# A change to a kernel

A Trainium2 kernel in raw Bass. Each change is traced through the code before it is run; then its result is given, and at the end why.

## The inputs

From the reference program:

~~~python
kernel_name = 'mk_seq_preln_d4_jaxref_r8_a78c78'
~~~

The reference program's inputs, by name, type and shape:

~~~text
L0_attn_x: float32 [16, 256, 128]
L0_attn_Wq: float32 [128, 1024]
L0_attn_Wk: float32 [128, 1024]
L0_attn_Wv: float32 [128, 1024]
L0_attn_Wg: float32 [128, 1024]
L0_attn_Wo: float32 [1024, 128]
L0_attn_w1: float32 [128, 342]
L0_attn_w2: float32 [128, 342]
L0_attn_w3: float32 [342, 128]
L0_attn_g_attn: float32 [128]
L0_attn_g_ffn: float32 [128]
L0_ffn_weight: float32 [128, 128]
L0_ffn_bias: float32 [128]
L1_attn_Wq: float32 [128, 128]
L1_attn_bq: float32 [128]
L1_attn_Wk: float32 [128, 128]
L1_attn_bk: float32 [128]
L1_attn_Wv: float32 [128, 128]
L1_attn_bv: float32 [128]
L1_attn_Wo: float32 [128, 128]
L1_attn_bo: float32 [128]
L1_ffn_wg: float32 [128, 8]
L1_ffn_w1: float32 [8, 128, 512]
L1_ffn_b1: float32 [8, 512]
L1_ffn_w2: float32 [8, 512, 128]
L1_ffn_b2: float32 [8, 128]
L2_attn_Wq: float32 [128, 128]
L2_attn_Wk: float32 [128, 128]
L2_attn_Wv: float32 [128, 128]
L2_attn_Wo: float32 [128, 128]
L2_ffn_ln1_g: float32 [128]
L2_ffn_ln1_b: float32 [128]
L2_ffn_w1: float32 [512, 128]
L2_ffn_b1: float32 [512]
L2_ffn_ln2_g: float32 [512]
L2_ffn_ln2_b: float32 [512]
L2_ffn_w2: float32 [128, 512]
L2_ffn_b2: float32 [128]
L3_attn_ln_gamma: float32 [128]
L3_attn_ln_beta: float32 [128]
L3_attn_W_in: float32 [128, 512]
L3_attn_b_in: float32 [512]
L3_attn_conv_w: float32 [4, 256]
L3_attn_conv_b: float32 [256]
L3_attn_W_x: float32 [256, 96]
L3_attn_W_dt: float32 [64, 256]
L3_attn_b_dt: float32 [256]
L3_attn_A_log: float32 [256, 16]
L3_attn_D: float32 [256]
L3_attn_W_out: float32 [256, 128]
L3_attn_b_out: float32 [128]
L3_ffn_router_w: float32 [128, 8]
L3_ffn_router_b: float32 [8]
L3_ffn_w1: float32 [8, 128, 512]
L3_ffn_b1: float32 [8, 512]
L3_ffn_w2: float32 [8, 512, 128]
L3_ffn_b2: float32 [8, 128]
L3_ffn_ln_g: float32 [128]
L3_ffn_ln_b: float32 [128]
~~~

## The kernel

This version passes the check below. Parts that the changes do not touch are left out, as marked.

~~~python
from contextlib import ExitStack
import concourse.bass as bass
import numpy as np
from concourse import mybir
F32 = mybir.dt.float32
BF16 = mybir.dt.bfloat16
I32 = mybir.dt.int32
ALU = mybir.AluOpType
ACT = mybir.ActivationFunctionType
AXX = mybir.AxisListType.X
ds = bass.ds
P = 128
SEQ = 256
NSEQ = 16
# ... lines 15 to 62 left out
    after, upto = np.where(u > t, 1.0, 0.0), np.where(u <= t, 1.0, 0.0)
# ... lines 64 to 90 left out
def load(nc, g):
    g.loaded = nc.alloc_semaphore("loaded")
    sig = Signals(nc, "load")
    sb = Space(nc, "load")
# ... lines 95 to 98 left out
    with nc.Block() as block:
# ... lines 100 to 104 left out
        def _(pool):
            pool.memset(g.ident[:, :], 0.0).then_inc(made, 1)
# ... lines 107 to 123 left out
    def __init__(self, g, sb, sig, eps2=None):
# ... lines 125 to 157 left out
class Finish:
    def __init__(self, g, sb, sig, n=2):
# ... lines 160 to 163 left out
    def vector(self, dve, u, i, s, x_ready):
        g = self.g
        wait_apart(dve, g, x_ready, i + 1)
# ... lines 167 to 175 left out
def gla(nc, g):
    sb, sig = Space(nc, "gla"), Signals(nc, "gla")
    pb = g.pb
    QK, PREP, EX, SC, OB = pb[0], (pb[1], pb[7]), pb[2:4], pb[4:6], pb[6]
    R = range(2)
# ... lines 181 to 186 left out
    sq = sb("sq", [P, 512])
# ... lines 188 to 230 left out
        before = ORDER[i]
# ... lines 232 to 275 left out
    def act_item(act, s, k, item):
# ... lines 277 to 280 left out
        if kind == "h":
            act.wait_ge(h_psum, s + 1)
            act.activation(hT[k][:, :], PB[:, 0:256], ACT.Copy).then_inc(h_ready, 1)
        if kind == "z":
            act.wait_ge(z_ready, s * 4 + (c + 1))
            act.activation(chunk_out(az, c), chunk_out(az, c), ACT.Exp, scale=-1.0).then_inc(ze_ready, 1)
        if kind == "k" or kind == "q":
            psum, done, summed = (k_psum, ksq_ready, kss_ready) if kind == "k" else (q_psum, qsq_ready, qss_ready)
            act.wait_ge(psum, s * 4 + (c + 1))
            if c:
                act.wait_ge(summed, s * 4 + c)
            elif kind == "q":
                act.wait_ge(kss_ready, s * 4 + 4)
            act.activation(sq[:, :], PB[:, :], ACT.Square).then_inc(done, 1)
# ... lines 295 to 297 left out
        if kind == "r":
            act.wait_ge(r_psum, s + 1)
            act.activation(rqT[k][0:64, :], PB[0:64, 0:256], ACT.Copy).then_inc(rqT_ready, 1)
    def dve_item(dve, s, k, item):
# ... lines 302 to 305 left out
        if kind == "z":
# ... lines 307 to 309 left out
            dve.scalar_tensor_tensor(out=chunk_out(az, c), in0=chunk_out(lna[k], c), scalar=-2.0, in1=PB[:, :],
                                     op0=ALU.mult, op1=ALU.add).then_inc(z_ready, 1)
        if kind == "k" or kind == "q":
            done, summed = (ksq_ready, kss_ready) if kind == "k" else (qsq_ready, qss_ready)
            dve.wait_ge(done, s * 4 + (c + 1))
            dve.tensor_reduce(ss[:, int(kind == "k"), c // 2, (c % 2) * 8:(c % 2 + 1) * 8],
                              sq[:, :].rearrange("p (h d) -> p h d", d=DK), AXX, ALU.add).then_inc(summed, 1)
# ... lines 317 to 392 left out
    def act_cross(act, s, hp):
        act.wait_ge(sc_ready, at(s, hp))
        act.activation(s0[hp % 2][:, :, P:2 * P], halves(SC[0][:, 256:512]), ACT.Copy).then_inc(cr_ready, 1)
# ... lines 396 to 428 left out
    def whole(project, one_back, two_back, item, tokens=None):
# ... lines 430 to 444 left out
    def start_of(item, tokens=None):
# ... lines 446 to 462 left out
    with nc.Block() as block:
# ... lines 464 to 469 left out
        def _(dve):
# ... lines 471 to 474 left out
            dve.tensor_tensor(heads[:, :], g.ident[:, 0:16], g.ident[:, 16:32], ALU.add).then_inc(headed, 1)
            dve.wait_ge(headed, 1)
            dve.tensor_tensor(heads[:, :], heads[:, :], g.ident[:, 32:48], ALU.add).then_inc(headed, 1)
# ... lines 478 to 491 left out
        def _(pool):
# ... lines 493 to 499 left out
            def scales(s):
                for j, out, summed, bounded, done in ((1, rnk[:, :, :], kss_ready, kmax_ready, rnk_ready),
                                                      (0, rnq[:, :, :], qss_ready, qmax_ready, rnq_ready)):
                    wait_apart(pool, g, summed, s * 4 + 4)
# ... lines 504 to 538 left out
def swiglu(nc, g):
    sb, sig = Space(nc, "ffn"), Signals(nc, "ffn")
    U = range(2)
# ... lines 542 to 554 left out
    hT_psum, hT_ready, ab_psum, e_ready, e1_ready, sig_ready, as_ready, m_ready, o_psum, z_ready, x_ready = (
# ... lines 556 to 558 left out
    B = [g.pb[4 * u + 1] for u in U]
    C = [g.pb[4 * u + 2] for u in U]
    T = [g.pb[4 * u + 3] for u in U]
    with nc.Block() as block:
# ... lines 563 to 568 left out
        def _(dve):
# ... lines 570 to 572 left out
            def tokens(i):
                for u in U:
                    for h in range(2):
                        ins = dve.bn_stats(st[u][:, h, :], g.y[:, ds(i * (4 * P) + (2 * u + h) * P, P)])
                    ins.then_inc(st_ready[u], 1)
                for u in U:
                    wait_apart(dve, g, st_ready[u], i + 1)
                    for h in range(2):
                        ins = dve.bn_aggr(mv[u][:, h, :], st[u][:, h, :])
                    ins.then_inc(mv_ready[u], 1)
                for u in U:
                    dve.wait_ge(mv_ready[u], i + 1)
                    dve.tensor_tensor(ms[u][:, :], mv[u][:, :, 0], mv[u][:, :, 0], ALU.mult).then_inc(m2_ready[u], 1)
                for u in U:
                    dve.wait_ge(m2_ready[u], i + 1)
                    dve.scalar_tensor_tensor(out=ms[u][:, :], in0=ms[u][:, :], scalar=1e-6, in1=mv[u][:, :, 1],
                                             op0=ALU.add, op1=ALU.add).then_inc(ms_ready[u], 1)
                for u in U:
                    if not isinstance(i, int):
                        dve.wait_ge(hT_psum[u], i)
                    dve.wait_ge(rr_ready[u], i + 1)
                    for h in range(2):
                        ins = dve.tensor_scalar(hn[u][:, h, :], g.y[:, ds(i * (4 * P) + (2 * u + h) * P, P)],
                                                rr[u][:, h:h + 1], None, ALU.mult)
                    ins.then_inc(hn_ready[u], 1)
            def gated(i):
                for u in U:
                    dve.wait_ge(sig_ready[u], i + 1)
                    dve.tensor_tensor(m[u][:, 0:2, :], e[u][:, 0:2, :], halves(A[u][0:FW, :]), ALU.mult)
                    dve.tensor_tensor(m[u][:, 2, :], e[u][:, 2, :], B[u][0:FW, 0:256], ALU.mult)\
                        .then_inc(as_ready[u], 1)
                for u in U:
                    dve.wait_ge(as_ready[u], i + 1)
                    dve.tensor_tensor(m[u][:, 0:2, :], m[u][:, 0:2, :], halves(C[u][0:FW, :]), ALU.mult)
                    dve.tensor_tensor(m[u][:, 2, :], m[u][:, 2, :], B[u][0:FW, 256:512], ALU.mult)\
                        .then_inc(m_ready[u], 1)
            def added(i):
                for u in U:
                    s = i * 2 + u
                    dve.wait_ge(o_psum[u], i + 1)
                    dve.tensor_tensor(z[u][:, :], T[u][:, 256:512], g.y[:, seq_cols(s)], ALU.add)\
                        .then_inc(z_ready[u], 1)
                    dve.wait_ge(z_ready[u], i + 1)
                    dve.tensor_tensor(g.x[:, seq_cols(s)], z[u][:, :], g.x[:, seq_cols(s)], ALU.add)\
                        .then_inc(x_ready[u], 1)
                for u in U:
                    fin.vector(dve, u, i, i * 2 + u, x_ready[u])
            tokens(0)
            with dve.Fori(0, NSEQ // 2 - 1) as i:
                tokens(i + 1)
                gated(i)
                added(i)
            gated(NSEQ // 2 - 1)
            added(NSEQ // 2 - 1)
        @block.gpsimd
        def _(pool):
            with pool.Fori(0, NSEQ // 2) as i:
# ... lines 630 to 634 left out
        def _(act):
            def tokens(i):
                for u in U:
                    act.wait_ge(hT_psum[u], i + 1)
                    act.activation(hT[u][:, :], T[u][:, 0:256], ACT.Copy).then_inc(hT_ready[u], 1)
            def gates(i, more):
                for u in U:
                    act.wait_ge(ab_psum[u], i + 1)
                    act.activation(e[u][:, 0:2, :], halves(A[u][0:FW, :]), ACT.Exp, scale=-1.0)
                    act.activation(e[u][:, 2, :], B[u][0:FW, 0:256], ACT.Exp, scale=-1.0).then_inc(e_ready[u], 1)
                if more:
                    tokens(i + 1)
# ... lines 647 to 652 left out
            tokens(0)
            with act.Fori(0, NSEQ // 2 - 1) as i:
# ... lines 655 to 657 left out
        def _(pe):
            pe.wait_ge(prep, 2)
            def tokens(i):
                for u in U:
                    pe.wait_ge(hn_ready[u], i + 1)
                    if not isinstance(i, int):
                        pe.wait_ge(x_ready[u], i - 1)
                    for h in range(2):
                        ins = pe.transpose(T[u][:, h * P:(h + 1) * P], hn[u][:, h, :], g.ident[:, :])
                    ins.then_inc(hT_psum[u], 1)
            def projected(i):
                for u in U:
                    pe.wait_ge(hT_ready[u], i + 1)
                    for w, outs in ((g.w1, (A[u][0:FW, 0:256], A[u][0:FW, 256:512], B[u][0:FW, 0:256])),
                                    (g.w2, (C[u][0:FW, 0:256], C[u][0:FW, 256:512], B[u][0:FW, 256:512]))):
# ... lines 673 to 675 left out
            def result(i, more=True):
                for u in U:
                    pe.wait_ge(m_ready[u], i + 1)
                    if more:
# ... lines 680 to 685 left out
            tokens(0)
            projected(0)
            tokens(1)
            result(0)
            with pe.Fori(1, NSEQ // 2 - 1) as i:
                projected(i)
                tokens(i + 1)
# ... lines 693 to 713 left out
        ins = dve.tensor_scalar(out[:, h, :], g.x[:, ds(s * (2 * P) + h * P, P)], mean_of(g, s * 2 + h),
                                scale_of(scale, s * 2 + h), ALU.subtract, ALU.mult)
    return ins
MX_STEPS = 12
def mx_quantise(chain, x, y, amax, sc, z, r, t, n):
# ... lines 719 to 724 left out
    chain.step(lambda u: dve.tensor_reduce(amax[u][:, :], blocks(x[u]), AXX, ALU.max, apply_absolute_value=True))
# ... lines 726 to 751 left out
def mx_linear(nc, g):
    sb, sig = Space(nc, "mx"), Signals(nc, "mx")
    U = range(2)
    norm = Norm(g, sb, sig)
    fin = Finish(g, sb, sig)
    xn = [sb(f"xn{u}", [P, 2, P]) for u in U]
# ... lines 758 to 763 left out
    xT = [sb(f"xT{u}", [P, SEQ]) for u in U]
    wT = sb("wT", [P, P])
    wq_steps, wT_psum, wT_ready = sig("wq"), sig("wTp"), sig("wT")
    steps, xd_ready, xT_psum, xT_ready, o_psum, x_ready = (
        sig("steps", 2), sig("xd", 2), sig("xTp", 2), sig("xT", 2), sig("op", 2), sig("x", 2))
    T = [g.pb[2 * u] for u in U]
    O = [g.pb[2 * u + 1] for u in U]
    with nc.Block() as block:
        @block.vector
        def _(dve):
            norm.vector(dve)
            ch = Chain(dve, [wq_steps], 0, MX_STEPS + 2, items=(0,))
            w = [g.mx_w[:, :]]
            mx_quantise(ch, w, [y[0]], [amax[0][:, 0:4]], [sc[0][:, 0:4]], z, r, t, 4)()
            ch.close()
# ... lines 779 to 789 stand in the diff
                    dve.tensor_tensor(g.x[:, seq_cols(s)], O[u][:, 0:256], g.x[:, seq_cols(s)], ALU.add)\
# ... lines 791 to 796 stand in the diff
        @block.scalar
        def _(act):
            with act.Fori(0, NSEQ // 2) as i:
                for u in U:
                    act.wait_ge(xT_psum[u], i + 1)
                    act.activation(xT[u][:, :], T[u][:, 0:256], ACT.Copy).then_inc(xT_ready[u], 1)
        @block.tensor
        def _(pe):
# ... lines 805 to 823 stand in the diff
    sb, sig = Space(nc, "ca"), Signals(nc, "ca")
    U = range(2)
    norm = Norm(g, sb, sig)
    fin = Finish(g, sb, sig)
    QS = float(P) ** -0.5
    bqs = sb("bqs", [P, 1])
    xn = [sb(f"xn{u}", [P, 2, P]) for u in U]
    xT = [sb(f"xT{u}", [P, SEQ]) for u in U]
# ... lines 832 to 842 left out
    names = ["xn", "xTp", "xT", "qkp", "vp", "qk", "v", "sp", "sm", "mx", "nmx", "p", "rinv", "pTp", "pT", "cp",
             "cT", "op", "z", "x"]
    (xn_ready, xT_psum, xT_ready, qk_psum, v_psum, qk_ready, v_ready, s_psum, sm_ready, mx_ready, nmx_ready,
     p_ready, rinv_ready, pT_psum, pT_ready, c_psum, cT_ready, o_psum, z_ready, x_ready) = [sig(n, 2) for n in names]
    B = [[g.pb[4 * u + j] for j in range(4)] for u in U]
    with nc.Block() as block:
        @block.vector
# ... lines 850 to 858 stand in the diff
                for u in U:
                    dve.wait_ge(s_psum[u], i + 1)
                    dve.tensor_tensor(sm[u][:, :], B[u][3][:, 0:384], g.causal[:, :], ALU.add)\
                        .then_inc(sm_ready[u], 1)
                for u in U:
                    dve.wait_ge(sm_ready[u], i + 1)
                    dve.tensor_reduce(mx[u][:, 0:1], sm[u][:, 0:P], AXX, ALU.max)
                    dve.tensor_reduce(mx[u][:, 1:2], sm[u][:, P:3 * P], AXX, ALU.max).then_inc(mx_ready[u], 1)
# ... lines 867 to 872 stand in the diff
                for u in U:
                    dve.wait_ge(c_psum[u], i + 1)
                    dve.tensor_copy(cT[u][:, :], B[u][1][:, 0:256]).then_inc(cT_ready[u], 1)
                for u in U:
# ... lines 877 to 879 left out
                    for h in range(2):
                        ins = dve.scalar_tensor_tensor(out=z[u][:, h * P:(h + 1) * P],
                                                       in0=B[u][2][:, h * P:(h + 1) * P],
                                                       scalar=rinv[u][:, h:h + 1], in1=g.l1_bo[:, :],
                                                       op0=ALU.mult, op1=ALU.add)
                    ins.then_inc(z_ready[u], 1)
                    dve.wait_ge(z_ready[u], i + 1)
                    dve.tensor_tensor(g.x[:, seq_cols(s)], z[u][:, :], g.x[:, seq_cols(s)], ALU.add)\
# ... lines 888 to 903 stand in the diff
                    act.activation(k[u][:, :], B[u][1][:, 256:512], ACT.Identity, bias=g.l1_bk[:, 0:1])\
                        .then_inc(qk_ready[u], 1)
                for u in U:
                    act.wait_ge(nmx_ready[u], i + 1)
                    act.activation(sm[u][:, 0:P], sm[u][:, 0:P], ACT.Exp, bias=mx[u][:, 0:1],
                                   accum_out=sums[u][:, 0:1])
                    act.activation(sm[u][:, P:3 * P], sm[u][:, P:3 * P], ACT.Exp, bias=mx[u][:, 1:2],
                                   accum_out=sums[u][:, 1:2]).then_inc(p_ready[u], 1)
# ... lines 912 to 930 stand in the diff
                        ins = pe.matmul(o, g.ones[0:1, :], g.l1_bv[:, :], start=False, stop=True)
                    ins.then_inc(v_psum[u], 1)
                for u in U:
                    pe.wait_ge(qk_ready[u], i + 1)
                    pe.matmul(B[u][3][:, 0:P], q[u][:, 0:P], k[u][:, 0:P], start=True, stop=True)
                    pe.matmul(B[u][3][:, P:3 * P], q[u][:, P:2 * P], k[u][:, :], start=True, stop=True)\
                        .then_inc(s_psum[u], 1)
                for u in U:
                    pe.wait_ge(p_ready[u], i + 1)
# ... lines 940 to 945 stand in the diff
                    pe.matmul(B[u][1][:, 0:P], v[u][:, 0:P], pT[u][:, 0:P], start=True, stop=True)
                    pe.matmul(B[u][1][:, P:2 * P], v[u][:, 0:P], pT[u][:, P:2 * P], start=True, stop=False)
                    pe.matmul(B[u][1][:, P:2 * P], v[u][:, P:2 * P], pT[u][:, 2 * P:3 * P], start=False, stop=True)\
                        .then_inc(c_psum[u], 1)
                for u in U:
                    pe.wait_ge(cT_ready[u], i + 1)
                    for h in range(2):
# ... lines 953 to 958 stand in the diff
HC = HID // P
GT = 4
NGROUP = NTILE // GT
CAP1 = 2 * ((NTILE * P + E_N - 1) // E_N)
CAP3 = int(NTILE * P * 1.5 / E_N)
def router(nc, g, name, w, bias, by_weight):
    sb, sig = Space(nc, name), Signals(nc, name)
    U = range(2)
    norm = Norm(g, sb, sig)
    xn = [sb(f"xn{u}", [P, 2, P]) for u in U]
    xT = [sb(f"xT{u}", [P, SEQ]) for u in U]
    lg = sb("lg", [P, NTILE * E_N])
    xn_ready, xT_psum, xT_ready, kept, lg_psum, lg_ready = (
        sig("xn", 2), sig("xTp", 2), sig("xT", 2), sig("kept", 2), sig("lgp", 2), sig("lg", 2))
# ... lines 973 to 982 left out
    hits, ones = sb("hits", [P, E_N], BF16), sb("ones", [P, P], BF16)
# ... lines 984 to 992 left out
    with nc.Block() as block:
        @block.vector
        def _(dve):
            norm.vector(dve)
            with dve.Fori(0, NSEQ // 2) as i:
                for u in U:
                    normalised(dve, g, xn[u], i * 2 + u, g.rs).then_inc(xn_ready[u], 1)
# ... lines 1000 to 1013 left out
            step(dve.tensor_reduce(m[:, :], lg3, AXX, ALU.max))
            step(dve.tensor_tensor(pr[:, :, :], lg3, per_tile(m), ALU.subtract))
            dve.wait_ge(exp_ready, 1)
            step(dve.tensor_reduce(s1[:, :], pr[:, :, :], AXX, ALU.add))
            step(dve.reciprocal(s1[:, :], s1[:, :]))
            step(dve.tensor_tensor(pr[:, :, :], pr[:, :, :], per_tile(s1), ALU.mult))
            for oh, top in ((oh1, p1), (oh2, p2)):
                step(dve.tensor_reduce(top[:, :], pr[:, :, :], AXX, ALU.max))
                step(dve.tensor_tensor(tmp[:, :, :], pr[:, :, :], per_tile(top), ALU.is_equal))
                step(dve.tensor_tensor(tmp[:, :, :], tmp[:, :, :], per_expert(g.expert_order[:, :]), ALU.mult))
                step(dve.tensor_reduce(m[:, :], tmp[:, :, :], AXX, ALU.max))
# ... lines 1025 to 1032 left out
            if by_weight:
# ... lines 1034 to 1039 left out
                step(dve.tensor_copy(ones[:, :], g.ones[:, :]))
                base = n[0]
                with dve.Fori(0, BITS) as b:
# ... lines 1043 to 1049 left out
                    with nc.allow_low_precision(reason="counts up to 32 are exact in bf16"):
                        dve.tensor_reduce(hits[:, :], hit[:, :, :].rearrange("p t e -> p e t"), AXX, ALU.add)\
# ... lines 1052 to 1097 left out
        def _(pool):
            norm.gpsimd(pool)
            with pool.Fori(0, NSEQ // 2) as i:
                for u in U:
                    pool.wait_ge(xT_ready[u], i + 1)
                    pool.tensor_copy(g.xT[:, seq_cols(i * 2 + u)], xT[u][:, :]).then_inc(kept[u], 1)
        @block.scalar
        def _(act):
            with act.Fori(0, NSEQ // 2) as i:
                for u in U:
                    act.wait_ge(xT_psum[u], i + 1)
                    act.activation(xT[u][:, :], T[u][:, 0:256], ACT.Copy).then_inc(xT_ready[u], 1)
# ... lines 1110 to 1115 left out
        def _(pe):
            with pe.Fori(0, NSEQ // 2) as i:
                for u in U:
                    pe.wait_ge(xn_ready[u], i + 1)
                    for h in range(2):
                        ins = pe.transpose(T[u][:, h * P:(h + 1) * P], xn[u][:, h, :], g.ident[:, :])
                    ins.then_inc(xT_psum[u], 1)
                for u in U:
                    pe.wait_ge(xT_ready[u], i + 1)
                    for h in range(2):
                        o = L[u][:, h * E_N:(h + 1) * E_N]
                        ins = pe.matmul(o, xT[u][:, h * P:(h + 1) * P], w[:, :], start=True, stop=bias is None)
                        if bias is not None:
                            ins = pe.matmul(o, g.ones[0:1, :], bias[:, :], start=False, stop=True)
                    ins.then_inc(lg_psum[u], 1)
            if by_weight:
                with pe.Fori(0, BITS) as b:
                    pe.wait_ge(hit_ready, b + 1)
                    pe.matmul(cnt_bank[:, 0:E_N], ones[:, :], hits[:, :], start=True, stop=True)\
                        .then_inc(cnt_psum, 1)
            pe.wait_ge(oh_ready, 1)
            for k in range(2):
# ... lines 1138 to 1141 left out
                pe.matmul(tot_bank[:, 0:256], g.ones[:, :], flat(oh), start=True, stop=True).then_inc(cum_psum, 1)
    sb.close()
    sig.close()
def experts(nc, g, name, w1, b1, w2, b2, last):
    sb, sig = Space(nc, name), Signals(nc, name)
# ... lines 1147 to 1159 left out
    y_psum, sum_ready, x_ready, st_ready, mv_ready, ve_ready, rs_ready, ln_ready = (
# ... lines 1161 to 1164 left out
    with nc.Block() as block:
        @block.gpsimd
        def _(pool):
            if not last:
                return
            with pool.Fori(0, NGROUP) as i:
# ... lines 1171 to 1173 left out
        def _(act):
            with act.Fori(0, NGROUP) as i:
                for e in range(E_N):
# ... lines 1177 to 1182 left out
                    if e == 2:
                        act.wait_ge(cT_psum, i + 1)
                        act.activation(cT[:, :], CB[0:E_N, :], ACT.Copy).then_inc(cT_ready, 1)
        @block.tensor
        def _(pe):
            with pe.Fori(0, NGROUP) as i:
                for e in range(E_N + 1):
                    if e < E_N:
                        for c in range(HC):
                            if e:
                                pe.wait_ge(h_ready[c], at(i, e - 1))
                            pe.matmul(H[c][:, :], w1[:, e, c * P:(c + 1) * P], g.xT[:, ds(i * GW, GW)], start=True, stop=True)\
                                .then_inc(h_psum[c], 1)
                    if e == 2:
                        pe.wait_ge(cg_ready, i + 1)
                        for t in range(GT):
                            ins = pe.transpose(CB[0:E_N, t * P:(t + 1) * P], cg[:, t * E_N:(t + 1) * E_N],
                                               g.ident[:, :])
# ... lines 1201 to 1219 left out
        def _(dve):
            dve.memset(free[:, :], 0.0).then_inc(y_free, 2)
            with dve.Fori(0, NGROUP) as i:
# ... lines 1223 to 1252 left out
                if not last:
                    dve.tensor_copy(g.mv[:, ds(i * (GT * 2), GT * 2)], mv[:, :, :].rearrange("p t k -> p (t k)"))
                    dve.tensor_copy(g.x[:, cols], flat).then_inc(x_ready, 1)
                    dve.wait_ge(x_ready, i + 1)
# ... lines 1257 to 1287 left out
def rope_attention(nc, g):
    sb, sig = Space(nc, "ra"), Signals(nc, "ra")
# ... lines 1290 to 1292 left out
    R = range(2)
    base, sel = sb("base", [P, 6, P]), sb("sel", [P, 6, RP, P], BF16)
    max_of, identb = sb("max_of", [P, RP], BF16), sb("identb", [P, P], BF16)
    xn, xT = sb("xn", [P, 2, P]), sb("xT", [P, SEQ])
# ... lines 1297 to 1316 left out
     o_psum, x_ready) = [sig(n) for n in names]
    def first(s):
        return isinstance(s, int) and s == 0
    def dve_prepare(dve, s, k, step):
        if step == 0:
            normalised(dve, g, xn, s, g.rs).then_inc(xn_ready, 1)
# ... lines 1323 to 1356 left out
    def act_prepare(act, s, k, step):
        if step == 0:
            act.wait_ge(xT_psum, s + 1)
            act.activation(xT[:, :], PR[0][:, 0:256], ACT.Copy).then_inc(xT_ready, 1)
        if step == 1:
            act.wait_ge(v_psum, s + 1)
            act.activation(v[k][:, :, :, 0:HD], PR[0][:, 256:512].rearrange("p (a h d) -> p a h d", a=2, h=RH),
                           ACT.Copy).then_inc(v_ready, 1)
# ... lines 1365 to 1386 left out
    def pe_prepare(pe, s, k, step):
        if step == 0:
            pe.wait_ge(xn_ready, s + 1)
            for h in range(2):
                ins = pe.transpose(PR[0][:, h * P:(h + 1) * P], xn[:, h, :], g.ident[:, :])
            ins.then_inc(xT_psum, 1)
        if step == 1:
            pe.wait_ge(xT_ready, s + 1)
            for j, w in enumerate((g.l2_Wq, g.l2_Wk)):
                ins = pe.matmul(PR[1][:, j * 256:(j + 1) * 256], w[:, :], xT[:, :], start=True, stop=True)
            ins.then_inc(qk_psum, 1)
            for h in range(2):
                ins = pe.matmul(PR[0][:, 256 + h * P:256 + (h + 1) * P], xT[:, h * P:(h + 1) * P], g.l2_Wv[:, :],
# ... lines 1400 to 1446 left out
    def pe_finish(pe, s, step):
        if step == 1:
            pe.wait_ge(cs0_ready, s + 1)
            pe.wait_ge(cs1_ready, s + 1)
            for t in range(2):
                for a in range(4):
                    ins = pe.transpose(PR[2 + t][:, a * P:(a + 1) * P], cs[:, a, t * P:(t + 1) * P], g.ident[:, :])
            ins.then_inc(ct_psum, 1)
        if step == 2:
            pe.wait_ge(cn_ready, s + 1)
            for t in range(2):
                ins = pe.transpose(PR[2][:, t * P:(t + 1) * P], cn[:, t, :], g.ident[:, :])
# ... lines 1459 to 1465 left out
    def act_finish(act, s, step):
        if step == 0:
            act.wait_ge(c_psum, s * RP + RP)
            act.activation(cs[:, 0:2, :], halves(CT[0][:, :]), ACT.Copy).then_inc(cs0_ready, 1)
        if step == 2:
            act.wait_ge(cnT_psum, s + 1)
            act.activation(cT[:, :], PR[2][:, 0:256], ACT.Copy).then_inc(cnT_ready, 1)
    def dve_finish(dve, s, step):
# ... lines 1474 to 1487 left out
        if step == 3:
            dve.wait_ge(o_psum, s + 1)
            dve.tensor_tensor(g.x[:, seq_cols(s)], PR[3][:, 0:256], g.x[:, seq_cols(s)], ALU.add)\
                .then_inc(x_ready, 1)
            fin.vector(dve, 0, s, s, x_ready)
    def turns(eng, start, body, end):
        start(eng)
        body(eng, 0, 0, 1)
        with eng.Fori(0, NSEQ // 2 - 1) as i:
# ... lines 1497 to 1500 left out
    def pe_maxima_of(pe, s, k, step, which):
        if 3 <= step < 7:
            if step == 3 and which[0] == 0 and not first(s):
                pe.wait_ge(x_ready, s - 1)
# ... lines 1505 to 1513 left out
    def pe_body(pe, s, k, nxt):
        for step in range(RP):
# ... lines 1516 to 1520 left out
            if front:
                pe.wait_ge(q_ready, nxt * 4 + (step - 2))
                pe.wait_ge(k_ready, nxt * 4 + (step - 2))
                if step == 3 and not first(s):
                    pe.wait_ge(x_ready, s)
# ... lines 1526 to 1567 left out
    with nc.Block() as block:
# ... lines 1569 to 1576 left out
        def _(dve):
# ... lines 1578 to 1582 left out
            dve.tensor_copy(identb[:, :], g.ident[:, :])
# ... lines 1584 to 1609 left out
def ternary_mlp(nc, g):
    sb, sig = Space(nc, "tm"), Signals(nc, "tm")
    U = range(2)
    norm = Norm(g, sb, sig, eps2=1e-5)
    fin = Finish(g, sb, sig)
    C4 = HID // P
    W2 = P + 1
# ... lines 1617 to 1621 left out
    w2g = sb("w2g", [P, C4, W2])
    shift = sb("shift", [P, C4, P])
    b1 = sb("b1", [P, C4])
    wsum, b2 = sb("wsum", [P, P]), sb("b2", [P, P])
    xn = [sb(f"xn{u}", [P, 2, P]) for u in U]
# ... lines 1627 to 1632 stand in the diff
    z = [sb(f"z{u}", [P, 2, P]) for u in U]
    prep, sum_psum, w_ready, fold_psum = sig("prep"), sig("sump"), sig("w"), sig("foldp")
    names = ["xn", "xTp", "xT", "hp", "a", "a2", "op", "nm", "m2", "ve", "r", "z", "z2", "x"]
    (xn_ready, xT_psum, xT_ready, h_psum, a_ready, a2_ready, o_psum, nm_ready, m2_ready, ve_ready, r_ready,
     z_ready, z2_ready, x_ready) = [sig(n, 2) for n in names]
    B = [[g.pb[4 * u + j] for j in range(4)] for u in U]
    with nc.Block() as block:
        @block.vector
        def _(dve):
# ... lines 1642 to 1648 left out
            dve.tensor_reduce(part[:, 0:1], w1, AXX, ALU.add, apply_absolute_value=True)
            step(dve.tensor_reduce(part[:, 1:2], w2, AXX, ALU.add, apply_absolute_value=True))
# ... lines 1651 to 1660 left out
            for c in range(C4):
                dve.tensor_scalar(shift[:, c, :], g.ones[:, :], g.l2_s2[:, c:c + 1], None, ALU.mult)
                dve.tensor_scalar(w2g[:, c, 0:P], g.l2_w2[:, c, :], g.l2_g2[:, c:c + 1], None, ALU.mult)
            step(dve.memset(w2g[:, :, P:W2], 1.0))
            dve.tensor_copy(scale[:, :], unit[:, :]).then_inc(w_ready, 1)
            dve.wait_ge(fold_psum, 1)
# ... lines 1667 to 1675 stand in the diff
                    dve.tensor_scalar(nm[u][:, :], o[:, :, P], -1.0 / HID, None, ALU.mult).then_inc(nm_ready[u], 1)
                    dve.wait_ge(nm_ready[u], i + 1)
                    dve.tensor_tensor(m2[u][:, :], nm[u][:, :], nm[u][:, :], ALU.mult).then_inc(m2_ready[u], 1)
                    dve.wait_ge(m2_ready[u], i * 2 + 1)
# ... lines 1680 to 1686 left out
                    ins.then_inc(z_ready[u], 1)
                for u in U:
                    s = i * 2 + u
                    dve.wait_ge(r_ready[u], i + 1)
                    dve.wait_ge(z_ready[u], i + 1)
                    for h in range(2):
                        ins = dve.scalar_tensor_tensor(out=z[u][:, h, :], in0=z[u][:, h, :], scalar=r[u][:, h:h + 1],
                                                       in1=b2[:, :], op0=ALU.mult, op1=ALU.add)
                    ins.then_inc(z2_ready[u], 1)
                    dve.wait_ge(z2_ready[u], i + 1)
                    dve.tensor_tensor(g.x[:, seq_cols(s)], z[u][:, :, :].rearrange("p a d -> p (a d)"),
# ... lines 1698 to 1703 stand in the diff
            with pool.Fori(0, NSEQ // 2) as i:
                for u in U:
                    pool.wait_ge(ve_ready[u], i + 1)
# ... lines 1707 to 1724 stand in the diff
            pe.matmul(g.pb[7][:, 0:2], g.ones[:, :], part[:, :], start=True, stop=True).then_inc(sum_psum, 1)
            pe.wait_ge(w_ready, 1)
            for c in range(C4):
                pe.matmul(g.pb[7][:, c:c + 1], g.l2_w1[:, c * P:(c + 1) * P], g.l2_s1[:, 0:1], start=True, stop=True)
            for c in range(C4):
                pe.matmul(g.pb[6][:, 0:P], g.ones[:, :], w2g[:, c, 0:P], start=(c == 0), stop=(c == C4 - 1))
            for c in range(C4):
# ... lines 1732 to 1761 stand in the diff
ND = DI // P
SG = 2
NG = NS // SG
def mamba(nc, g):
    sb, sig = Space(nc, "mb"), Signals(nc, "mb")
    norm = Norm(g, sb, sig, eps2=1e-5)
    st, mv = sb("st", [P, 2, 6]), sb("mv", [P, 4])
    R = range(2)
# ... lines 1770 to 1773 left out
    xn = sb("xn", [P, 2, P])
    xT = sb("xT", [P, SEQ])
# ... lines 1776 to 1795 left out
    prep, a_ready, bin_psum = sig("prep"), sig("aready"), sig("binp")
    names = ["xn", "xTp", "xT", "urp", "ub", "cv", "e1", "pe", "ucs", "uc", "xdp", "xd", "dp", "z", "az", "ez", "lz",
             "dl", "du", "dA", "bc", "dbu", "hs", "hc", "y", "yy", "op", "xz", "x", "st", "mv", "mvs",
             "bc1", "bc2", "bcr"]
    (xn_ready, xT_psum, xT_ready, ur_psum, ub_ready, cv_ready, e_ready, e1_ready, rc_ready, uc_ready, xd_psum,
     xd_ready, d_psum, z_ready, az_ready, ez_ready, lz_ready, dl_ready, du_ready, dA_ready, bc_psum, dbu_ready,
     hs_ready, hc_ready, y_psum, yy_ready, o_psum, xz_ready, x_ready, st_ready, mv_ready, mvs_ready,
# ... lines 1803 to 1843 left out
    def dve_tokens(dve, s):
        normalised(dve, g, xn, s, g.rs12).then_inc(xn_ready, 1)
    def act_prepare(act, s, k, stage):
        if stage == 0:
            act.wait_ge(xT_psum, s + 1)
            act.activation(xT[:, :], TB[:, 0:256], ACT.Copy).then_inc(xT_ready, 1)
# ... lines 1850 to 1868 left out
        if stage == 4:
            act.wait_ge(xd_psum, s + 1)
            act.activation(xd[:, :], TB[:, 0:256], ACT.Copy)
            act.activation(bc32[:, :], TB[:, 256:512], ACT.Copy)
            act.activation(part[:, :], TB[:, 256:512], ACT.Copy).then_inc(xd_ready, 1)
        if stage == 5:
# ... lines 1875 to 1877 left out
            ins.then_inc(z_ready, 1)
            act.wait_ge(z_ready, s + 1)
# ... lines 1880 to 1884 left out
    def pe_prepare(pe, s, k, stage):
        if stage == 0:
            pe.wait_ge(xn_ready, s + 1)
            for h in range(2):
                ins = pe.transpose(TB[:, h * P:(h + 1) * P], xn[:, h, :], g.ident[:, :])
            ins.then_inc(xT_psum, 1)
        if stage == 1:
            pe.wait_ge(xT_ready, s + 1)
            for c in range(4):
                ins = pe.matmul((UB, RB)[c // 2][:, (c % 2) * 256:(c % 2 + 1) * 256], win[:, c * P:(c + 1) * P],
                                xT[:, :], start=True, stop=True)
# ... lines 1896 to 1941 left out
    def dve_residual(dve, s, k):
# ... lines 1943 to 1946 left out
        dve.tensor_tensor(g.x[:, seq_cols(s)], x0f, g.x[:, seq_cols(s)], ALU.add).then_inc(x_ready, 1)
        wait_apart(dve, g, x_ready, s + 1)
# ... lines 1949 to 1970 left out
    def pe_sum(pe, s, k, n):
        pe.matmul(YB[:, :], g.ident[:, :], hc[n % 2][:, :, :].rearrange("p c t -> p (c t)"), start=(n == 0),
                  stop=(n == NS - 1)).then_inc(y_psum, 1)
    def pe_out(pe, s, k):
        pe.wait_ge(yy_ready, s * 2 + 2)
        for h in range(2):
# ... lines 1977 to 1979 left out
            ins = pe.matmul(o, g.ones[0:1, :], g.b_out[:, :], start=False, stop=True)
# ... lines 1981 to 1984 left out
    def turns(start, body, end):
        def run(eng):
            start(eng)
            body(eng, 0, 0, 1)
            with eng.Fori(0, NSEQ // 2 - 1) as i:
# ... lines 1990 to 2057 left out
    with nc.Block() as block:
# ... lines 2059 to 2062 left out
        def _(dve):
# ... lines 2064 to 2077 left out
            dve.wait_ge(a_ready, 1)
# ... lines 2079 to 2082 left out
        def _(act):
            act.activation(A[:, :, :], g.A_log[:, :, :], ACT.Exp).then_inc(a_ready, 1)
# ... lines 2085 to 2099 left out
    sig = Signals(nc, "store")
# ... lines 2101 to 2110 left out
def program(nc, ins, consts, out):
    g = Globals()
    ctx = ExitStack()
    with ctx:
        def sb(name, shape, dt=F32):
            return ctx.enter_context(nc.sbuf_tensor(name, shape, dt))
        g.pb = [ctx.enter_context(nc.psum_tensor(f"bank{b}", [P, 512], F32)) for b in range(8)]
# ... lines 2118 to 2120 left out
        g.ident, g.neg_half, g.ones = sb("ident", [P, P]), sb("neg_half", [P, NTILE]), sb("ones", [P, P])
        g.scrap, g.waits, g.pool = sb("scrap", [P, 64]), 0, nc.gpsimd
        g.zeros, g.xT, g.coef = sb("zeros", [P, NTILE]), sb("xT_or_y", [P, NTILE * P]), sb("coef", [P, NTILE * E_N])
# ... lines 2124 to 2223 left out
    arrays, ins, consts = {}, {}, {}
# ... lines 2225 to 2227 left out
        ins[name] = nc.dram_tensor(f"in_{name}", a.shape, mybir.dt.from_np(a.dtype), kind="ExternalInput").ap()
# ... lines 2229 to 2235 left out
~~~

## The check

Each version is built for the chip and then run in the instruction-level simulator with its race detector on. The run must end, and the outputs must be finite and agree with the reference within bounds. A version can fail by a data race, a semaphore race, a deadlock, NaN or inf, wrong values, a read of memory that it has not written, or a refusal by the build. The simulator fills memory that was never written with NaN and refuses most reads of bytes that still belong to an earlier tile.

## Change 1, to the kernel above

~~~diff
--- before.py
+++ after.py
@@ -779,11 +779,15 @@
             dve.wait_ge(wT_psum, 1)
             dve.tensor_copy(wT[:, :], T[0][:, 0:P]).then_inc(wT_ready, 1)
             flat = [xn[u][:, :, :].rearrange("p a b -> p (a b)") for u in U]
-            with dve.Fori(0, NSEQ // 2) as i:
+            def quantised(i):
+                if not isinstance(i, int):
+                    for u in U:
+                        dve.wait_ge(xT_psum[u], i)
                 ch = Chain(dve, steps, i, MX_STEPS + 3)
                 ch.step(lambda u: normalised(dve, g, xn[u], i * 2 + u, g.rs))
                 mx_quantise(ch, flat, y, amax, sc, z, r, t, 8)()
                 ch.close()
+            def added(i):
                 for u in U:
                     s = i * 2 + u
                     dve.wait_ge(o_psum[u], i + 1)
@@ -791,6 +795,11 @@
                         .then_inc(x_ready[u], 1)
                 for u in U:
                     fin.vector(dve, u, i, i * 2 + u, x_ready[u])
+            quantised(0)
+            with dve.Fori(0, NSEQ // 2 - 1) as i:
+                quantised(i + 1)
+                added(i)
+            added(NSEQ // 2 - 1)
         @block.gpsimd
         def _(pool):
             norm.gpsimd(pool)
@@ -805,19 +814,24 @@
             pe.wait_ge(wq_steps, MX_STEPS + 2)
             pe.transpose(T[0][:, 0:P], g.mx_w[:, :], g.ident[:, :]).then_inc(wT_psum, 1)
             pe.wait_ge(wT_ready, 1)
-            with pe.Fori(0, NSEQ // 2) as i:
+            def product(i):
                 for u in U:
                     pe.wait_ge(steps[u], i * (MX_STEPS + 3) + MX_STEPS + 3)
                     for h in range(2):
                         ins = pe.transpose(T[u][:, h * P:(h + 1) * P], xn[u][:, h, :], g.ident[:, :])
                     ins.then_inc(xT_psum[u], 1)
                 for u in U:
+                    if not isinstance(i, int) or i:
+                        pe.wait_ge(x_ready[u], i)
                     pe.wait_ge(xT_ready[u], i + 1)
                     for h in range(2):
                         o = O[u][:, h * P:(h + 1) * P]
                         pe.matmul(o, xT[u][:, h * P:(h + 1) * P], wT[:, :], start=True, stop=False)
                         ins = pe.matmul(o, g.ones[0:1, :], g.mx_b[:, :], start=False, stop=True)
                     ins.then_inc(o_psum[u], 1)
+            product(0)
+            with pe.Fori(1, NSEQ // 2) as i:
+                product(i)
     sb.close()
     sig.close()
 def causal_attention(nc, g):
@@ -850,9 +864,12 @@
         def _(dve):
             norm.vector(dve)
             dve.tensor_scalar(bqs[:, :], g.l1_bq[:, :], QS, None, ALU.mult).then_inc(prep, 1)
-            with dve.Fori(0, NSEQ // 2) as i:
-                for u in U:
+            def tokens(i):
+                for u in U:
+                    if not isinstance(i, int):
+                        dve.wait_ge(xT_psum[u], i)
                     normalised(dve, g, xn[u], i * 2 + u, g.rs).then_inc(xn_ready[u], 1)
+            def attended(i, more=True):
                 for u in U:
                     dve.wait_ge(v_psum[u], i + 1)
                     dve.tensor_copy(v[u][:, :], B[u][2][:, 0:256]).then_inc(v_ready[u], 1)
@@ -867,6 +884,8 @@
                 for u in U:
                     dve.wait_ge(mx_ready[u], i + 1)
                     dve.tensor_scalar(mx[u][:, :], mx[u][:, :], -1.0, None, ALU.mult).then_inc(nmx_ready[u], 1)
+                if more:
+                    tokens(i + 1)
                 for u in U:
                     dve.wait_ge(p_ready[u], i + 1)
                     dve.reciprocal(rinv[u][:, :], sums[u][:, :]).then_inc(rinv_ready[u], 1)
@@ -888,16 +907,21 @@
                         .then_inc(x_ready[u], 1)
                 for u in U:
                     fin.vector(dve, u, i, i * 2 + u, x_ready[u])
+            tokens(0)
+            with dve.Fori(0, NSEQ // 2 - 1) as i:
+                attended(i)
+            attended(NSEQ // 2 - 1, False)
         @block.gpsimd
         def _(pool):
             norm.gpsimd(pool)
         @block.scalar
         def _(act):
             act.wait_ge(prep, 1)
-            with act.Fori(0, NSEQ // 2) as i:
+            def tokens(i):
                 for u in U:
                     act.wait_ge(xT_psum[u], i + 1)
-                    act.activation(xT[u][:, :], B[u][0][:, 0:256], ACT.Copy).then_inc(xT_ready[u], 1)
+                    act.activation(xT[u][:, :], B[u][3][:, 0:256], ACT.Copy).then_inc(xT_ready[u], 1)
+            def attended(i, more=True):
                 for u in U:
                     act.wait_ge(qk_psum[u], i + 1)
                     act.activation(q[u][:, :], B[u][1][:, 0:256], ACT.Identity, bias=bqs[:, 0:1], scale=QS)
@@ -912,19 +936,28 @@
                 for u in U:
                     act.wait_ge(pT_psum[u], i + 1)
                     act.activation(pT[u][:, :], B[u][0][:, 0:384], ACT.Copy).then_inc(pT_ready[u], 1)
+                if more:
+                    tokens(i + 1)
+            tokens(0)
+            with act.Fori(0, NSEQ // 2 - 1) as i:
+                attended(i)
+            attended(NSEQ // 2 - 1, False)
         @block.tensor
         def _(pe):
-            with pe.Fori(0, NSEQ // 2) as i:
+            def tokens(i):
                 for u in U:
                     pe.wait_ge(xn_ready[u], i + 1)
                     for h in range(2):
-                        ins = pe.transpose(B[u][0][:, h * P:(h + 1) * P], xn[u][:, h, :], g.ident[:, :])
+                        ins = pe.transpose(B[u][3][:, h * P:(h + 1) * P], xn[u][:, h, :], g.ident[:, :])
                     ins.then_inc(xT_psum[u], 1)
+            def attended(i, more=True):
                 for u in U:
                     pe.wait_ge(xT_ready[u], i + 1)
                     pe.matmul(B[u][1][:, 0:256], g.l1_Wq[:, :], xT[u][:, :], start=True, stop=True)
                     pe.matmul(B[u][1][:, 256:512], g.l1_Wk[:, :], xT[u][:, :], start=True, stop=True)\
                         .then_inc(qk_psum[u], 1)
+                    if not isinstance(i, int) or i:
+                        pe.wait_ge(x_ready[u], i)
                     for h in range(2):
                         o = B[u][2][:, h * P:(h + 1) * P]
                         pe.matmul(o, xT[u][:, h * P:(h + 1) * P], g.l1_Wv[:, :], start=True, stop=False)
@@ -940,6 +973,8 @@
                     for j in range(3):
                         ins = pe.transpose(B[u][0][:, j * P:(j + 1) * P], sm[u][:, j * P:(j + 1) * P], g.ident[:, :])
                     ins.then_inc(pT_psum[u], 1)
+                if more:
+                    tokens(i + 1)
                 for u in U:
                     pe.wait_ge(pT_ready[u], i + 1)
                     pe.wait_ge(v_ready[u], i + 1)
@@ -953,6 +988,11 @@
                         ins = pe.matmul(B[u][2][:, h * P:(h + 1) * P], cT[u][:, h * P:(h + 1) * P], g.l1_Wo[:, :],
                                         start=True, stop=True)
                     ins.then_inc(o_psum[u], 1)
+            tokens(0)
+            attended(0)
+            with pe.Fori(1, NSEQ // 2 - 1) as i:
+                attended(i)
+            attended(NSEQ // 2 - 1, False)
     sb.close()
     sig.close()
 E_N, HID = 8, 512
@@ -1627,6 +1667,7 @@
     xT = [sb(f"xT{u}", [P, SEQ]) for u in U]
     a = [sb(f"a{u}", [P, C4, SEQ]) for u in U]
     a2 = [sb(f"a2{u}", [P, C4, SEQ]) for u in U]
+    a2s, sq_ready = [sb(f"a2s{u}", [P, SEQ]) for u in U], sig("sq", 2)
     nm = [sb(f"nm{u}", [P, 2]) for u in U]
     m2 = [sb(f"m2{u}", [P, 2]) for u in U]
     r = [sb(f"r{u}", [P, 2]) for u in U]
@@ -1667,9 +1708,21 @@
             dve.tensor_tensor(b1[:, :], g.pb[7][:, 0:C4], g.l2_b1[:, :], ALU.add)
             dve.tensor_copy(wsum[:, :], g.pb[6][:, 0:P])
             step(dve.tensor_copy(b2[:, :], g.pb[5][:, 0:P]))
-            with dve.Fori(0, NSEQ // 2) as i:
-                for u in U:
+            def tokens(i):
+                for u in U:
+                    if not isinstance(i, int):
+                        dve.wait_ge(xT_psum[u], i)
                     normalised(dve, g, xn[u], i * 2 + u, g.rs12).then_inc(xn_ready[u], 1)
+            def summed(i, more=True):
+                if more:
+                    tokens(i + 1)
+                for u in U:
+                    dve.wait_ge(a_ready[u], i + 1)
+                    dve.tensor_tensor(a2[u][:, :, :], a[u][:, :, :], a[u][:, :, :], ALU.mult).then_inc(sq_ready[u], 1)
+                for u in U:
+                    dve.wait_ge(sq_ready[u], i + 1)
+                    dve.tensor_reduce(a2s[u][:, :], a2[u][:, :, :].rearrange("p c t -> p t c"), AXX, ALU.add)\
+                        .then_inc(a2_ready[u], 1)
                 for u in U:
                     dve.wait_ge(o_psum[u], i + 1)
                     o = B[u][3][:, :].rearrange("p (a n) -> p a n", a=2)
@@ -1698,6 +1751,10 @@
                                       g.x[:, seq_cols(s)], ALU.add).then_inc(x_ready[u], 1)
                 for u in U:
                     fin.vector(dve, u, i, i * 2 + u, x_ready[u])
+            tokens(0)
+            with dve.Fori(0, NSEQ // 2 - 1) as i:
+                summed(i)
+            summed(NSEQ // 2 - 1, False)
         @block.gpsimd
         def _(pool):
             norm.gpsimd(pool)
@@ -1707,18 +1764,23 @@
                     pool.tensor_tensor(r[u][:, :], m2[u][:, :], g.neg_half[:, 0:2], ALU.pow).then_inc(r_ready[u], 1)
         @block.scalar
         def _(act):
-            with act.Fori(0, NSEQ // 2) as i:
+            def tokens(i):
                 for u in U:
                     act.wait_ge(xT_psum[u], i + 1)
                     act.activation(xT[u][:, :], B[u][0][:, 0:256], ACT.Copy).then_inc(xT_ready[u], 1)
+            def hidden(i, more=True):
                 for u in U:
                     act.wait_ge(h_psum[u], i + 1)
                     for c in range(C4):
                         ins = act.activation(a[u][:, c, :], B[u][1 + c // 2][:, (c % 2) * 256:(c % 2 + 1) * 256],
                                              ACT.Gelu, bias=b1[:, c:c + 1])
                     ins.then_inc(a_ready[u], 1)
-                    act.wait_ge(a_ready[u], i + 1)
-                    act.activation(a2[u][:, :, :], a[u][:, :, :], ACT.Square).then_inc(a2_ready[u], 1)
+                if more:
+                    tokens(i + 1)
+            tokens(0)
+            with act.Fori(0, NSEQ // 2 - 1) as i:
+                hidden(i)
+            hidden(NSEQ // 2 - 1, False)
         @block.tensor
         def _(pe):
             pe.wait_ge(prep, 1)
@@ -1732,30 +1794,40 @@
                 pe.matmul(g.pb[5][:, 0:P], shift[:, c, :], g.l2_w2[:, c, :], start=(c == 0), stop=False)
             pe.matmul(g.pb[5][:, 0:P], g.ones[0:1, :], g.l2_b2[:, :], start=False, stop=True).then_inc(fold_psum, 1)
             pe.wait_ge(prep, 16)
-            with pe.Fori(0, NSEQ // 2) as i:
+            def tokens(i):
                 for u in U:
                     pe.wait_ge(xn_ready[u], i + 1)
                     for h in range(2):
                         ins = pe.transpose(B[u][0][:, h * P:(h + 1) * P], xn[u][:, h, :], g.ident[:, :])
                     ins.then_inc(xT_psum[u], 1)
+            def mlp(i, more=True):
                 for u in U:
                     pe.wait_ge(xT_ready[u], i + 1)
                     for c in range(C4):
                         ins = pe.matmul(B[u][1 + c // 2][:, (c % 2) * 256:(c % 2 + 1) * 256],
                                         w1g[:, c * P:(c + 1) * P], xT[u][:, :], start=True, stop=True)
                     ins.then_inc(h_psum[u], 1)
+                if more:
+                    tokens(i + 1)
                 for u in U:
                     pe.wait_ge(a_ready[u], i + 1)
+                    if not isinstance(i, int) or i:
+                        pe.wait_ge(z_ready[u], i)
                     for h in range(2):
                         for c in range(C4):
                             pe.matmul(B[u][3][:, h * 256:h * 256 + W2], a[u][:, c, h * P:(h + 1) * P], w2g[:, c, :],
                                       start=(c == 0), stop=(c == C4 - 1))
+                for u in U:
                     pe.wait_ge(a2_ready[u], i + 1)
                     for h in range(2):
-                        for c in range(C4):
-                            ins = pe.matmul(B[u][3][:, h * 256 + W2:h * 256 + W2 + 1], a2[u][:, c, h * P:(h + 1) * P],
-                                            g.ones[:, 0:1], start=(c == 0), stop=(c == C4 - 1))
+                        ins = pe.matmul(B[u][3][:, h * 256 + W2:h * 256 + W2 + 1], a2s[u][:, h * P:(h + 1) * P],
+                                        g.ones[:, 0:1], start=True, stop=True)
                     ins.then_inc(o_psum[u], 1)
+            tokens(0)
+            mlp(0)
+            with pe.Fori(1, NSEQ // 2 - 1) as i:
+                mlp(i)
+            mlp(NSEQ // 2 - 1, False)
     sb.close()
     sig.close()
 DI, NS, DR = 256, 16, 64
~~~

### Trace

**Step 1. Hunks in order.**
- mx_linear, DVE: the loop is split into `quantised(i)` (writes xn, y and scratch, increments `steps`) and `added(i)` (reads O[u], writes g.x). `quantised(i + 1)` runs before `added(i)`. New wait on `xT_psum`.
- mx_linear, PE: `product(i)`, item 0 peeled, new wait `x_ready[u] >= i` before O[u] is written.
- causal_attention, DVE: `tokens(i + 1)` sits after the nmx step, with a wait on `xT_psum`.
- causal_attention, ACT and PE: the xn transposes move from bank B[u][0] to B[u][3]; tokens(i + 1) is placed after the pT work; PE waits on `x_ready` before it writes B[u][2].
- ternary_mlp: new `a2s0/1` [128,256] fp32 and `sq_ready`. Squaring moves from ACT to DVE, with a reduce over c. PE sums a2s by one matmul per h. PE waits on `z_ready` before B[u][3]. Tokens are pipelined on DVE, ACT and PE.

**Step 2. mx_linear, trip counts.** DVE: quantised(0); i=0 gives quantised(1), added(0); i=3 gives quantised(4), added(3); i=6 gives quantised(7), added(6); then added(7). PE: product(0), then 1 to 7. ACT keeps 0 to 7. All cover eight items once. `steps` for item 4 ends at 4*15+15 = 75, the value PE waits for. The bodies of Chain and its close are left out, but the base `i` and per-item count 15 are unchanged.

**Step 3. mx_linear, xn.** Can quantised(4) overwrite xn while PE transposes item 3? With argument i+1 = 4 the wait is `xT_psum[u] >= 4`, reached only when item 3's transposes complete. Item 1 waits for 1. Item 0 has no earlier reader. That wait also puts item 3's last chain write behind PE's `steps` wait, so no write-after-write is loose. Scratch between items stays inside the DVE chain.

**Step 4. mx_linear, PSUM and xT.** O[u] is bank 2u+1. Matmuls of item 4 wait `x_ready[u] >= 4`, incremented by the add that reads O[u] for item 3. T[u] of item 4 is written after PE waited `xT_ready[u] >= 4` in product(3), so ACT has read it. xT[u] used to be protected through DVE's `o_psum` wait; what remains? ACT waits `xT_psum[u] >= 5`, set by a transpose issued after item 3's matmuls. The Trainium skill's TensorE page says matmuls complete in program order, so the older reads are finished.

**Step 5. mx_linear, progress.** quantised(i+1) needs item i's transposes; PE reaches them after product(i-1), which needs x_ready i-1 and o-side work already supplied. product(i)'s matmuls need x_ready i, given by added(i-1), which DVE issued before quantised(i+1). No cycle. g.x columns of item i+1 are read before added(i+1) writes them; added(i) touches other columns. Finish works at index i, while normalised reads means at i+1.

**Step 6. causal_attention, bank 3.** Writers of B[u][3]: transposes of tokens, scores. Readers: ACT's xT copy, DVE's mask add. Could tokens(1) hit the bank while DVE reads scores of item 0? PE has waited `p_ready[u] >= 1` for both u by the pT block; p_ready follows nmx, mx and sm_ready, and sm_ready is the add that reads the bank. Could scores of item 1 hit it while ACT copies xT? attended(1) begins with `pe.wait_ge(xT_ready[u], i + 1)`, value 2, after that copy. The ACT copy itself names B[u][3], matching the transpose.

**Step 7. causal_attention, other banks.** B[u][0] now holds only pT; PE waits `pT_ready` each item before coming back. B[u][1]: q and k are read before `qk_ready`, context before `cT_ready`, both waited by PE. B[u][2]: the residual path reads it at z, then x_ready; v matmuls of item i wait `x_ready[u] >= i`. Item 7 waits 7, supplied by DVE's sixth-index trip. The accumulating pairs remain adjacent, so no start clears an open group.

**Step 8. causal_attention, SBUF.** xn: tokens(i+1) waits `xT_psum >= i+1`. xT: rewritten after transposes that follow the q, k, v matmuls in PE order. v: DVE rewrites after v_psum i+2, issued after the context matmuls. sm and pT: next writes hang on s_psum and pT_psum, later than the PE reads. sums: ACT rewrites it after nmx of the next item, behind DVE's reciprocal on its FIFO.

**Step 9. causal_attention, order.** PE runs attended(0), 1 to 6, 7 without tokens; tokens 0 to 7 are each emitted once on DVE, ACT and PE. Is there a cycle at PE's tokens(i+1)? It needs xn_ready i+2; DVE gives that before its p_ready wait. ACT copies pT before waiting for the new transposes, so PE's later pT_ready wait is met.

**Step 10. ternary_mlp, new operands.** DVE multiplies a by a in SBUF, fp32, [128,4,256], same start quadrant. It waits `a_ready`. The reduce waits `sq_ready >= i+1` and sees [128,256,4], reducing c into [128,256]; fp32 output. PE multiplies a2s[:, h*128:(h+1)*128] by ones[:,0:1] into one column: the partition sum of four-chunk sums, which equals the old 512-term sum. start and stop are both true. Its clear of the bank's bits follows complete groups at columns 0..128 and 256..384, and data is kept.

**Step 11. ternary_mlp, lifetimes.** May ACT's Gelu of item 1 overwrite a while DVE squares item 0? ACT needs h_psum 2; PE issues those matmuls only after `a2_ready[u] >= 1` for both u, which follows the squares. a2s: DVE rewrites it after it has waited `o_psum[u] >= i+1`, behind the matmul read. a2 is written and read by DVE alone now; the reduce finished before a2_ready, PE and o_psum.

**Step 12. ternary_mlp, banks.** B[u][0]: PE waited xT_ready before the next transposes. Banks 1 and 2: a_ready was waited. Bank 3: `z_ready[u] >= i`. Does anything read bank 3 after z_ready? The printed tail uses z, r, b2; lines 1680 to 1686 are left out but precede that increment in the per-u loop. Preparation banks 5 to 7 are freed by `prep` 16, before PE tokens(0).

**Step 13. ternary_mlp, progress and space.** PE tokens(i+1) needs xn, which summed(i) makes first. PE then needs a, z of i-1 and a2s, all without depending on later PE work. ACT's tokens follow its Gelus. Counts are eight throughout. Growth is 2 KiB per partition and two semaphores; the total cannot be formed. `wait_apart` uses g.waits and a 64-column scrap, and is now emitted more often; its body is left out, so this stays a residual doubt.

**Step 14. Weighing.** No race, cycle or wrong index was found. The riskiest new access is ACT rewriting a[u] while DVE squares it, closed by `pe.wait_ge(a2_ready[u], i + 1)` ahead of the next h matmuls. The bank 3 reuse in attention is closed by p_ready and xT_ready. The version is expected to pass, with the unseen helpers as the remaining risk.

Verdict before the run: it passes the check (chance of passing: 87 in 100).

### Result

The version passed the check.

## Why change 1 passed

A near version failed with a data race:

~~~text
PsumBankConflict: PSUM bank conflict (core 0): PE WRITE(bank1) and the earlier DVE READ(bank1) both use PSUM bank 1, partitions 0-31, and nothing orders them: the earlier instruction is DVE instruction #2739 and engine PE is only synchronized with DVE instructions through #2738.
Prior Instruction I-3773 : DVE TensorTensor out=[dt.float32@x_set:R[DVE_tmp_3780][[4096, 128], [1, 256]]] in=[dt.float32@bank1_set:[[512, 128], [1, 256]], dt.float32@x_set:R[DVE_tmp_3780][[4096, 128], [1, 256]]] op=AluOpType.add  update:S[mx_x0]++1
[cut]
~~~

From that version to this one:

~~~diff
--- before.py
+++ after.py
@@ -815,5 +815,5 @@
             pe.transpose(T[0][:, 0:P], g.mx_w[:, :], g.ident[:, :]).then_inc(wT_psum, 1)
             pe.wait_ge(wT_ready, 1)
-            with pe.Fori(0, NSEQ // 2) as i:
+            def product(i):
                 for u in U:
                     pe.wait_ge(steps[u], i * (MX_STEPS + 3) + MX_STEPS + 3)
@@ -822,4 +822,6 @@
                     ins.then_inc(xT_psum[u], 1)
                 for u in U:
+                    if not isinstance(i, int) or i:
+                        pe.wait_ge(x_ready[u], i)
                     pe.wait_ge(xT_ready[u], i + 1)
                     for h in range(2):
@@ -828,4 +830,7 @@
                         ins = pe.matmul(o, g.ones[0:1, :], g.mx_b[:, :], start=False, stop=True)
                     ins.then_inc(o_psum[u], 1)
+            product(0)
+            with pe.Fori(1, NSEQ // 2) as i:
+                product(i)
     sb.close()
     sig.close()
~~~

The near version breaks at bank O[u] in `mx_linear`. DVE now runs `quantised(i + 1)` before `added(i)`, so `steps` for item i+1 can be complete while the add still has to read O[u] for item i. The old PE wait, `pe.wait_ge(steps[u], i * (MX_STEPS + 3) + MX_STEPS + 3)`, therefore no longer covers that read. In the kernel before the change it did, because the adds of item i came before item i+1's chain on DVE.

The new line `pe.wait_ge(x_ready[u], i)` restores the order. The add that reads O[u] increments `x_ready[u]`, and the add of item i-1 brings it to i. Item 0 has no earlier read, so `product(0)` is peeled and skips the wait.

The near version lacks the wait. Its message names a PE write to bank1, which is O[0], against I-3773, the DVE add that updates `mx_x0`. PE was synchronized only through #2738, one short of the add, #2739. The rule comes from the message, and the Trainium skill's PSUM page agrees: a TensorE write and a VectorE read of one bank and quadrant at the same time is a collision. There it ends in status 1004 with wrong data possible, so the near version would likely be harmful on a chip too, though that is not run.

The trace in hindsight. The forecast was right. Step 4 decided it: item 4's matmuls wait for `x_ready[u] >= 4`, set by item 3's add, and step 5 showed that this wait closes no cycle. Step 12 rested on left-out lines for the reads of bank 3 before `z_ready` and for what `prep` 16 covers; step 2 rested on the unseen `Chain` and step 13 on `wait_apart`. The pass settles those doubts for the simulator only. Step 14 named the rewrite of `a[u]` as riskiest, while the near version shows O[u] in `mx_linear` as a place that breaks without its wait; step 4 had already closed it.

To carry over. When a loop is pipelined so that the next item's preparation runs before the current item's last PSUM read, check whether the old wait on the preparation semaphore still covers that read, and look for a wait that shows the reading instruction complete, such as one on its own increment or on that of a later compute instruction of its engine.
